# A change to a kernel

A Trainium2 kernel in raw Bass. Each change is traced through the code before it is run; then its result is given, and at the end why.

## The inputs

From the reference program:

~~~python
kernel_name = 'mk_seq_preln_d2_jaxref_r8_4d438c'
~~~

The reference program's inputs, by name, type and shape:

~~~text
L0_attn_query: float32 [8, 256, 256]
L0_attn_key: float32 [2, 256, 256]
L0_attn_value: float32 [2, 256, 256]
L0_attn_Wqkv: float32 [768, 256]
L0_attn_Wproj: float32 [256, 256]
L0_attn_bproj: float32 [256]
L0_ffn_select_weight: float32 [8, 256, 8]
L0_ffn_select_mean_diff: float32 [8, 256]
L0_ffn_imp_center: float32 [8]
L0_ffn_imp_slope: float32 [8]
L0_ffn_lora_update: float32 [8, 256, 8]
L0_ffn_lora_degen: float32 [8, 256, 8]
L0_ffn_bias_w: float32 [8, 256]
L0_ffn_debias_w: float32 [8, 256]
L1_attn_Wq: float32 [16, 256, 16]
L1_attn_bq: float32 [16, 16]
L1_attn_Wk: float32 [4, 256, 16]
L1_attn_bk: float32 [4, 16]
L1_attn_Wv: float32 [4, 256, 16]
L1_attn_bv: float32 [4, 16]
L1_ffn_router_w: float32 [32, 256]
L1_ffn_expert_bias: float32 [32]
L1_ffn_gate_w: float32 [32, 128, 256]
L1_ffn_up_w: float32 [32, 128, 256]
L1_ffn_down_w: float32 [32, 256, 128]
L1_ffn_shared_gate_w: float32 [128, 256]
L1_ffn_shared_up_w: float32 [128, 256]
L1_ffn_shared_down_w: float32 [256, 128]
~~~

## The kernel

This version passes the check below. Parts that the changes do not touch are left out, as marked.

~~~python
from contextlib import ExitStack
import numpy as np
import concourse.bass as bass
from concourse import mybir
ALU = mybir.AluOpType
ACT = mybir.ActivationFunctionType
AX = mybir.AxisListType
F32 = mybir.dt.float32
BF16 = mybir.dt.bfloat16
I32 = mybir.dt.int32
U32 = mybir.dt.uint32
P = 128
SEQS, SEQ, D = 8, 256, 256
TOKENS = SEQS * SEQ
TILES = TOKENS // P
KD = D // P
HEADS, HD = 16, 16
GROUPS = 4
CHUNK = 512
CHUNKS = TOKENS // CHUNK
CT = CHUNK // P
CS = SEQS // CHUNKS
QT = SEQ // P
VW = HD + 1
PARTS = 3
STACK = 6 * HD
# ... lines 27 to 31 left out
NSEL, SELW, LORA = 8, 8, 8
FW = NSEL * SELW + NSEL + NSEL * LORA
MW = NSEL * LORA + NSEL
EXPERTS, INNER, TOPK = 32, 128, 4
# ... lines 36 to 51 left out
JOB_BANKS = 8
SLOTS, RESTS = 8, 4
def front_jobs():
    jobs = [(0, "T0"), (0, "T1")]
    for c in range(CHUNKS):
        jobs += [(c, "Q0"), (c, "Q1"), (c, "K0"), (c, "K1")]
        if c + 1 < CHUNKS:
            jobs += [(c + 1, "T0"), (c + 1, "T1")]
        jobs += [(c, "V0"), (c, "V1")]
# ... lines 61 to 63 left out
UNITS_FROM = JOBS0.index((CHUNKS - 2, "V0"))
FRONT_UNITS = {UNITS_FROM + i: (2 * i, 2 * i + 1) for i in range(4)}
FIRST_MAXIMA = JOBS0.index((CHUNKS - 1, "K1"))
JOB_BANK = [job % JOB_BANKS if job < UNITS_FROM else 5 + (job - UNITS_FROM) % 3 for job in range(len(JOBS0))]
def same_bank(job):
    return max([j for j in range(job) if JOB_BANK[j] == JOB_BANK[job]], default=None)
def last_on(banks):
    return max(j for j in range(UNITS_FROM) if JOB_BANK[j] in banks)
WAVE = "ABCDEFGH"
# ... lines 73 to 86 stand in the diff
    [[(qt, h, 2, SEQ) for qt in range(QT)] for h in range(0, HEADS, 2)],
    [[(0, h + 4 * i, 4, P) for i in range(2)] for h in range(0, HEADS, 8)]
    + [[(1, h + 2 * i, 2, SEQ) for i in range(2)] for h in range(0, HEADS, 4)],
# ... lines 90 to 127 left out
RING_AT = [{use: n for n, use in enumerate(uses)} for uses in RING_USES]
def before_job(job, kinds):
    return len([j for j in JOBS0[:job] if j[1][0] in kinds])
def heads_of_kv(layer, h):
    return h if layer == 0 else h // (HEADS // GROUPS)
def two_block_kernel(nc, x_in, wqkv0, wproj, bproj, wffn, debias, wdown, center, slope,
                     wqkv1, bq1, bk1, bv1, router, ebias, wexp_in, out):
    ctx = ExitStack()
    with ctx:
        def sb(name, shape, dt=F32):
            return ctx.enter_context(nc.sbuf_tensor(name, shape, dt))
# ... lines 139 to 154 left out
        HALF_PARTS, RESTS_SIZE = SLOTS // 2 * PARTS * CHUNK // 2, RESTS * CHUNK
# ... lines 156 to 161 left out
        xnT0 = cut(arena, RING_AT_F + HALF_PARTS + RESTS_SIZE + CT * D, 2 * KD * CHUNK,
                   "p (b k t) -> p b k t", b=2, k=KD)
        xn1 = [cut(arena, NORMS_AT + i * CT * D, CT * D, "p (t d) -> p t d", t=CT) for i in range(3)]
# ... lines 165 to 170 stand in the diff
        wp = cut(attn_w, KD * 3 * D, KD * D, "p (k n) -> p k n", k=KD)
        w1 = cut(attn_w, KD * 4 * D, KD * (D + 2 * GROUPS * HD), "p (k n) -> p k n", k=KD)
        xbT = cut(attn_w, 2 * D, 2 * D, "p (b k t) -> p b k t", b=2, k=KD)
# ... lines 174 to 179 left out
        wf = cut(ffn_w, 0, KD * FW, "p (k f) -> p k f", k=KD)
        wdb = sb("wdb", [P, KD, NSEL])
        wd_all = sb("wd", [P, D])
# ... lines 183 to 190 stand in the diff
        identb = sb("identb", [P, P], BF16)
        ones = sb("ones", [P, P])
        mask_s = sb("mask_s", [P, P], BF16)
# ... lines 194 to 205 left out
        KS1_AT, KS1_C = ONE_AT + CHUNKS * STACK_C // 2, GROUPS * CHUNK // 2
        ks1 = [cut(arena, KS1_AT + c * KS1_C, KS1_C).bitcast(BF16).rearrange(stack, h=GROUPS)[0:ROWS]
               for c in range(CHUNKS)]
        qs, ks = (qs0, qs1), (ks0, ks1)
        v = [cut(arena, V_AT, TILES * HEADS * VW, "p (t h w) -> p t h w", t=TILES, h=HEADS),
             cut(arena, V1_AT, TILES * GROUPS * VW, "p (t h w) -> p t h w", t=TILES, h=GROUPS)]
        PARTS_AT = NORMS_AT + 8 * CT * D
        parts = part_slots((PARTS_AT, PARTS_AT + HALF_PARTS + RESTS_SIZE))
# ... lines 214 to 219 left out
        p_ring = [cut(exps, 0, P_RING * width, "p (r t) -> p r t", r=P_RING) for width in P_WIDTH]
# ... lines 221 to 233 left out
        ROW_AT = V1_AT + TILES * GROUPS * VW
# ... lines 235 to 252 left out
        width = sb("width", [P, CT])
# ... lines 254 to 261 left out
        after = cut(arena, SMALL, EXPERTS * EXPERTS, "p (e f) -> p e f", e=EXPERTS)
# ... lines 263 to 276 left out
        before = sb("before", [P, P], BF16)
# ... lines 278 to 294 left out
        banks = ctx.enter_context(nc.psum_tensor("banks", [P, 8 * 512], F32))
        bank = [cut(banks, 512 * i, 512) for i in range(8)]
        pair_bank = [cut(banks, 1024 * i, 1024) for i in range(2)]
        st_bank, pv_bank = bank[4:7], bank[7]
        scratch = [nc.dram_tensor(f"parts_dram{n}", [CHUNKS, PARTS, c, CHUNK], BF16, kind="Internal").ap()
                   for n, c in ((0, 2 * D), (1, D + GROUPS * HD))]
# ... lines 301 to 317 left out
        job_ready = [sem(f"job_ready{n}") for n in range(2)]
        mid_turned = sem("mid_turned")
        mid_done = sem("mid_done")
# ... lines 321 to 323 left out
        hi_ready = [sem(f"hi_ready{n}") for n in range(2)]
# ... lines 325 to 404 left out
        QK_ROWS = D + GROUPS * HD
# ... lines 406 to 410 left out
        def wide(row, n):
            return row.broadcast_to([P, n])
        def halves(w):
            return w.rearrange("(k p) n -> p k n", p=P)
# ... lines 415 to 421 left out
        FINITE = float(np.exp(np.float32(80.0)))
        WEIGHTS = [
            (wf[:, :, :], halves(wffn)), (wdb[:, :, :], halves(debias)),
# ... lines 425 to 431 stand in the diff
        def stack_chunk(eng, n, c):
            kv = HEADS if n == 0 else GROUPS
            for blk in range(6):
                rows = block_rows(blk)
                eng.dma_start(qs[n][c][rows, :, :].rearrange("d h t -> d (h t)"),
                              scratch[n][c, Q_PARTS[blk], 0:D, :].rearrange("(d h) t -> d (h t)", d=HD)
                              ).then_inc(stacked[n][c], 16)
                eng.dma_start(ks[n][c][rows, :, :].rearrange("d h t -> d (h t)"),
                              scratch[n][c, K_PARTS[blk], D:D + kv * HD, :].rearrange("(d h) t -> d (h t)", d=HD)
# ... lines 441 to 451 left out
        def mid_bank(job):
            return bank[(job - len(JOBS1)) % JOB_BANKS]
# ... lines 454 to 461 left out
        def added(k, t):
            return (TOPK - 1 - k) * len(DVE_TILES) + DVE_TILES.index(t) + 1
        def multiplied(k, t):
            return (TOPK - 1 - k) * len(PE_TILES) + PE_TILES.index(t) + 1
        def root_of(eng, step, j):
# ... lines 467 to 470 left out
            step(eng.tensor_scalar(y.bitcast(I32), s0.bitcast(I32), -0.5, float(0x5F3759DF), ALU.mult, ALU.add))
            for twice, once in ((-10 / 3, 5.0), (-640 / 27, 20480 / 81)):
                step(eng.tensor_tensor(t, s0, y, ALU.mult))
                step(eng.tensor_tensor(t, t, y, ALU.mult))
                step(eng.scalar_tensor_tensor(out=t, in0=t, scalar=twice, in1=t, op0=ALU.add, op1=ALU.mult))
                step(eng.scalar_tensor_tensor(out=y, in0=t, scalar=once, in1=y, op0=ALU.add, op1=ALU.mult))
# ... lines 477 to 480 left out
        def _(sp):
            xr = x_in.rearrange("(t p) d -> p t d", p=P)
            for c in range(CHUNKS):
                at = slice(c * CT, (c + 1) * CT)
                sp.dma_start(x_first[:, at, :], xr[:, at, :]).then_inc(part_loaded[c], 16)
                if c == 0:
                    sp.dma_start(w0[:, :, :], halves(wqkv0)).then_inc(qkv_loaded, 16)
            for dst, src in WEIGHTS:
                sp.dma_start(dst, src).then_inc(weights_loaded, 16)
# ... lines 490 to 516 left out
            sp.dma_start(x[:, :, :], xr).then_inc(x_loaded, 16)
            sp.dma_start(xs.rearrange("(e r) c -> r e c", e=EXPERTS)[0:P, :, :],
                         zero[:, 0:XW].unsqueeze(1).broadcast_to([P, EXPERTS, XW])).then_inc(xs_cleared, 16)
# ... lines 520 to 526 stand in the diff
                                 parts[j % SLOTS][0:rows]).then_inc(saved[1][j % SLOTS], 16)
            def stack_middle(c):
                wait_saved(sp, 1, range(3 * c, 3 * c + 3))
# ... lines 530 to 571 left out
            def starts_of(first, size):
                return nc.values_load_multi_w_load_instructions(
                    start_i[0:1, first:first + size] if isinstance(first, int) else start_i[0:1, bass.ds(first, size)],
                    engines=[mybir.EngineType.SP], min_val=0, max_val=EXPERTS * TOKENS - P,
                    skip_runtime_bounds_check_because="a block's first row lies in its expert's rows")[1]
# ... lines 577 to 608 left out
        def _(pool):
            pool.memset(ident[:, :], 0.0).then_inc(pool_step, 1)
# ... lines 611 to 615 left out
            pool.memset(width[:, :], float(D)).then_inc(constants_made, 1)
# ... lines 617 to 621 left out
            pool.memset(v[0][:, :, :, HD:VW], 1.0).then_inc(constants_made, 1)
# ... lines 623 to 625 left out
            pool.affine_select(out=ident[:, :], in_=ident[:, :], compare_op=ALU.not_equal, fill=1.0, base=0,
# ... lines 627 to 634 left out
            pool.tensor_copy(identb[:, :], ident[:, :]).then_inc(constants_made, 1)
# ... lines 636 to 655 left out
            pool.tensor_tensor(x[:, :, :], x[:, :, :], bpb[:, :].unsqueeze(1).broadcast_to([P, TILES, D]), ALU.add
                               ).then_inc(bias_added, 1)
            pool.wait_ge(divided[0], SEQS * QT)
            pool.memset(v[1][:, :, :, HD:VW], 1.0).then_inc(ones1_made, 1)
            def scale(stage, c):
                i = NORM_STAGES.index((stage, c))
# ... lines 662 to 665 left out
                if stage == "B":
                    then(pool.tensor_tensor(xx[:, at], rstd[:, at], rstd[:, at], ALU.mult))
                    then(pool.tensor_tensor(xx[:, at], xx[:, at], mv[:, at, 1], ALU.mult))
                    pool.tensor_tensor(xx[:, at], xx[:, at], width[:, :], ALU.mult).then_inc(squares_ready, 1)
            def scale_kept(c):
                at = slice(c * CT, (c + 1) * CT)
                pool.wait_ge(keep_found, c + 1)
                pool.wait_ge(norm_ready, NORM_STAGES.index(("B", c)) + 1)
                then(pool.tensor_tensor(row_scale[:, at], keep[c % 2][:, :], rstd[:, at], ALU.mult))
# ... lines 675 to 681 stand in the diff
                    pool.wait_ge(mid_ready[1], j + 1)
                    if rows < P:
                        pool.wait_ge(low_ready[1], j)
                    pool.tensor_tensor(parts[i][0:rows, 2, :], rest[0:rows, j % RESTS, :], parts[i][0:rows, 1, :],
                                       ALU.subtract).then_inc(low_ready[1], 1)
                pool.wait_ge(low_ready[1], j + 1)
            for tick in range(TICKS):
                for stage, c in wave(tick, "FBHD"):
                    if stage == "H":
# ... lines 691 to 749 left out
        def _(act):
            def front():
                def middle(j):
                    i = j % SLOTS
                    job = JOBS0.index(SPLIT0[j])
# ... lines 755 to 762 left out
                for job, (c, kind) in enumerate(JOBS0):
                    src = bank[JOB_BANK[job]]
                    if kind == "V1" and c + 2 < CHUNKS:
                        deviation(c + 2)
                    if kind[0] == "T":
                        act.wait_ge(job_ready[0], job + 1)
                        act.activation(xnT0[:, c % 2, int(kind[1]), :], src, ACT.Copy).then_inc(front_turned, 1)
                    elif kind[0] in "QK":
                        j = SPLIT0.index((c, kind))
# ... lines 772 to 774 left out
                        act.wait_ge(job_ready[0], job + 1)
                        act.activation(parts0[i][:, 0, :], src, ACT.Copy).then_inc(hi_ready[0], 1)
# ... lines 777 to 782 left out
            def turn_copy(c, kind, dst):
                job = JOBS1.index((c, kind))
                act.wait_ge(job_ready[1], job + 1)
                act.activation(dst, mid_bank(job)[0:dst.shape[0], :], ACT.Copy).then_inc(mid_turned, 1)
            def normalize(stage, c, dst, ready, gated):
                act.wait_ge(norm_ready, NORM_STAGES.index((stage, c)) + 1)
                if ready is xn1_ready and c >= 3:
                    act.wait_ge(job_ready[1], JOBS1.index((c - 3, "TC1")) + 1)
                for t in range(CT):
                    n = c * CT + t
                    act.activation(dst[:, t, :], x[:, n, :], ACT.Identity, bias=shift[:, n:n + 1],
# ... lines 794 to 796 left out
            def add_kept(c):
                act.wait_ge(keep_scaled, c + 1)
                for n in range(c * CT, (c + 1) * CT):
                    ins = act.activation(x[:, n, :], x[:, n, :], ACT.Identity, bias=row_shift[:, n:n + 1],
                                         scale=row_scale[:, n:n + 1])
                ins.then_inc(kept, 1)
            def gate_exp(c):
                act.wait_ge(logit_ready, c + 1)
# ... lines 805 to 811 stand in the diff
                    src = mid_bank(job)
                    if j >= SLOTS:
# ... lines 814 to 827 stand in the diff
                    act.activation(parts[j % SLOTS][0:rows, 1, :], rest[0:rows, j % RESTS, :],
                                   ACT.Copy).then_inc(mid_ready[1], 1)
            def copy_maxima(n, b):
# ... lines 831 to 842 left out
            def normalize_row(b, q):
                t = b * QT + q
                act.wait_ge(rows_scaled, b + 1)
                act.activation(xn4[:, t, 0:D], x[:, t, :], ACT.Identity, bias=shift[:, t:t + 1],
# ... lines 847 to 855 left out
            def soften(j):
# ... lines 857 to 860 left out
                act.activation(ln[:, 0:n, :], ex[:, 0:n, :], ACT.Ln, bias=1.0).then_inc(soft_ready, 1)
            def attention(n):
                if n:
                    copy_maxima(n, 0)
                for b in range(SEQS):
                    for s in range(HEADS):
# ... lines 867 to 870 left out
                        act.activation(p_ring[n][:, i % P_RING, :], st_bank[RING_AT[n]["s", b, s] % 3][:, 0:P_WIDTH[n]], ACT.Exp,
                                       scale=HD ** -0.5).then_inc(exp_ready[n], 1)
# ... lines 873 to 876 left out
                        if n and b and s in NORMS:
                            normalize_row(b - 1, NORMS.index(s))
# ... lines 879 to 890 left out
            for tick in range(TICKS):
                for stage, c in wave(tick, "HAEGC"):
                    if stage == "H":
# ... lines 894 to 896 left out
                    else:
                        for k in range(KD):
                            turn_copy(c, f"T{stage}{k}", turned["ACG".index(stage)][:, k, :])
                gated = dict(wave(tick, "D")).get("D")
                last_norm = [stage for stage, c in wave(tick, "FB")][-1:]
                for stage, c in wave(tick, "FBHE"):
                    if stage == "F":
                        normalize("F", c, xn2[c % 2], xn2_ready, gated if last_norm == ["F"] else None)
                    elif stage == "B":
                        normalize("B", c, xn1[c % 3], xn1_ready, gated)
                    elif stage == "H":
# ... lines 908 to 960 left out
            for k in range(TOPK - 1, -1, -1):
                for i, t in enumerate(PE_TILES):
                    act.activation(spread_w[:, k, i, :], ident[:, :], ACT.Copy, scale=pk[1][:, t, k:k + 1]
# ... lines 964 to 969 left out
        def _(pe):
            pe.wait_ge(constants_made, CONSTANTS)
            pe.wait_ge(qkv_loaded, 16)
            def front():
                for job, (c, kind) in enumerate(JOBS0):
                    b = bank[JOB_BANK[job]]
                    old = same_bank(job)
                    if old is not None:
                        if JOBS0[old][1][0] == "T":
                            pe.wait_ge(front_turned, before_job(old + 1, "T"))
                        else:
                            pe.wait_ge(front_done, before_job(old + 1, "QKV"))
                    m = int(kind[1])
                    if kind[0] == "T":
                        pe.wait_ge(xn_ready, (c + 1) * CT)
                        for t in range(CT):
                            ins = pe.transpose(b[:, t * P:(t + 1) * P], xn0[:, t, m * P:(m + 1) * P], ident[:, :])
                    elif kind[0] in "QK":
                        if kind == "Q0":
                            pe.wait_ge(front_turned, (c + 1) * KD)
                        col = (D if kind[0] == "K" else 0) + m * P
                        for k in range(KD):
                            ins = pe.matmul(b, w0[:, k, col:col + P], xnT0[:, c % 2, k, :],
# ... lines 993 to 999 left out
                    ins.then_inc(job_ready[0], 1)
# ... lines 1001 to 1007 left out
            def middle_bank(c, kind):
                job = JOBS1.index((c, kind))
                old = job - JOB_BANKS
                if old >= 0:
                    if JOBS1[old][1][0] == "T":
# ... lines 1013 to 1018 stand in the diff
                at = int(kind[2]) * P
                for t in range(CT):
                    ins = pe.transpose(dst[0:size, t * P:(t + 1) * P], rows[:, t, at:at + size], ident[:, :])
                ins.then_inc(job_ready[1], 1)
            def wait_turned(c, kind):
                pe.wait_ge(mid_turned, turned_upto(JOBS1.index((c, kind))))
            def by_tokens(c, kind, src, w, width):
                dst = middle_bank(c, kind)
                for t in range(2):
                    tok = (2 * int(kind[2]) + t) * P
                    for k in range(KD):
                        ins = pe.matmul(dst[:, t * width:(t + 1) * width], src[:, k, tok:tok + P], w[:, k, :],
                                        start=(k == 0), stop=(k == KD - 1))
                ins.then_inc(job_ready[1], 1)
            def out_project(c):
                wait_turned(c, "TA1")
                for i in range(2):
                    by_tokens(c, f"OP{i}", ctxT, wp, D)
# ... lines 1037 to 1040 left out
            def bring_down(c):
                wait_turned(c, "TM0")
                for i in range(2):
                    dst = middle_bank(c, f"DN{i}")
                    for t in range(2):
                        tok = (2 * i + t) * P
                        ins = pe.matmul(dst[:, t * D:(t + 1) * D], mT[c % 2][:, tok:tok + P], wd[:, :],
                                        start=True, stop=True)
# ... lines 1049 to 1068 stand in the diff
                pe.wait_ge(products_made, 1)
                for k in range(KD):
                    ins = pe.matmul(dst[:, 0:FW], ones[:, :], prod[:, k, :], start=(k == 0), stop=(k == KD - 1))
                ins.then_inc(job_ready[1], 1)
            def middle(tick):
                for stage, c in wave(tick, "FBHDAEGC"):
                    if stage == "F":
                        bring_down(c)
                    elif stage == "B":
                        out_project(c)
                    elif stage == "H":
# ... lines 1080 to 1151 left out
            def values(n, i):
# ... lines 1153 to 1156 left out
                col = r % 2 * SEQ
                for step in range(QT):
                    kt = step if n == 0 else 1 - step
                    for j in range(ROUND):
# ... lines 1161 to 1164 left out
                        if n == 0:
                            ins = pe.matmul(pv_bank[rows, col:col + SEQ], vals, p[:, kt * SEQ:(kt + 1) * SEQ],
                                            start=(kt == 0), stop=(kt == QT - 1))
                        elif kt == 1:
                            ins = pe.matmul(pv_bank[rows, col + P:col + SEQ], vals, p[:, SEQ:SEQ + P],
                                            start=True, stop=False, skip_group_check=True)
                        else:
                            ins = pe.matmul(pv_bank[rows, col:col + SEQ], vals, p[:, 0:SEQ],
                                            start=False, stop=True, skip_group_check=True)
                ins.then_inc(pv_ready[n], 1)
            def turn_back(n, b):
                pe.wait_ge(pvs_ready[n], (b + 1) * ROUNDS)
                for qt in range(QT):
                    wait_ring(n, ("t", b, qt))
                    dst = st_bank[RING_AT[n]["t", b, qt] % 3]
                    for grp in range(ROUNDS):
                        ins = pe.transpose(dst[:, grp * P:(grp + 1) * P],
                                           pvs[:, grp, qt * P:(qt + 1) * P], ident[:, :])
                    ins.then_inc(turned_back[n], 1)
            def turn_rows(b):
# ... lines 1185 to 1187 left out
                for k in range(KD):
                    for t in range(QT):
                        at = (k * QT + t) * P
                        ins = pe.transpose(dst[:, at:at + P], xn4[:, b * QT + t, k * P:(k + 1) * P], ident[:, :])
# ... lines 1192 to 1225 left out
            def spread():
                pe.wait_ge(values_made, 1)
                for i in range(4):
                    ins = pe.matmul(bank[6][:, i * P:i * P + BLOCKS], vec[:, i:i + 1].broadcast_to([P, P]),
                                    ident[:, 0:BLOCKS], start=True, stop=True)
# ... lines 1231 to 1250 left out
            def attention(n):
                for b, k in first_pairs(n):
                    pair(n, b, k)
                    if (b, k) == (0, len(PAIRS[n]) - 1):
                        pe.wait_ge(mid_done, done_upto(len(JOBS1)))
# ... lines 1256 to 1310 left out
            pe.wait_ge(mid_turned, turned_upto(len(JOBS1)))
            pe.wait_ge(mid_done, done_upto(len(JOBS1) - 5))
# ... lines 1313 to 1333 left out
            def turn_hidden(b, p):
                pe.wait_ge(hid_ready, b + 1)
                pe.transpose(bank[4 + p][:, 0:P], hid[:, p, :], ident[:, :]).then_inc(hid_turned, 1)
# ... lines 1337 to 1374 left out
            for i, t in enumerate(PE_TILES):
                pe.matmul(bank[i // 2][:, i % 2 * D:(i % 2 + 1) * D], ident[:, :], x[:, t, :], start=(i % 2 == 0),
# ... lines 1377 to 1384 left out
        def _(dve):
# ... lines 1386 to 1391 left out
            def front_norm(c):
# ... lines 1393 to 1401 left out
                dve.tensor_scalar(var[:, at], mv[:, at, 1], EPS, None, ALU.add).then_inc(var_ready[0], 1)
                dve.wait_ge(sd_ready, c + 1)
                step(0, dve.reciprocal(rstd[:, at], sd[:, at]))
                if c:
                    dve.wait_ge(job_ready[0], JOBS0.index((c - 1, "T1")) + 1)
# ... lines 1407 to 1409 left out
            def front():
                front_norm(0)
                front_norm(1)
                for job, (c, kind) in enumerate(JOBS0):
                    b = bank[JOB_BANK[job]]
                    if kind[0] in "QK":
                        j = SPLIT0.index((c, kind))
                        dve.wait_ge(hi_ready[0], j + 1)
# ... lines 1418 to 1421 left out
                    elif kind[0] == "V":
                        dve.wait_ge(job_ready[0], job + 1)
                        tile = c * CT + 2 * int(kind[1])
                        dve.tensor_copy(v[0][:, tile:tile + 2, :, 0:HD].rearrange("p t h d -> p (t h) d"),
                                        b.rearrange("p (a d) -> p a d", d=HD)).then_inc(front_done, 1)
# ... lines 1427 to 1430 left out
            def add_pairs(c, kinds):
                for i, kind in enumerate(kinds):
                    job = JOBS1.index((c, kind))
                    rows = x[:, c * CT + 2 * i:c * CT + 2 * i + 2, :]
                    dve.wait_ge(job_ready[1], job + 1)
                    dve.tensor_tensor(rows, rows, mid_bank(job).rearrange("p (t d) -> p t d", t=2), ALU.add
                                      ).then_inc(mid_done, 1)
            def statistics(c, last):
                at = slice(c * CT, (c + 1) * CT)
                dve.wait_ge(mid_done, done_upto(JOBS1.index((c, last))))
# ... lines 1441 to 1446 left out
                dve.tensor_scalar(var[:, at], mv[:, at, 1], EPS, None, ALU.add)
                dve.tensor_scalar(nmean[:, at], mv[:, at, 0], -1.0, None, ALU.mult).then_inc(var_ready[1], 1)
            def gate_inputs(c):
                for i in range(2):
                    job = JOBS1.index((c, f"SL{i}"))
                    dve.wait_ge(job_ready[1], job + 1)
                    dve.tensor_tensor(g[c % 2][:, 2 * i:2 * i + 2, :],
                                      mid_bank(job)[:, 0:2 * FW].rearrange("p (t f) -> p t f", t=2),
                                      constb[:, :].unsqueeze(1).broadcast_to([P, 2, FW]), ALU.subtract
                                      ).then_inc(mid_done, 1)
            def gate(c):
                p = c % 2
                a = NSEL * SELW
                wide = [P, CT, NSEL]
                s0, s1, s2, s3 = (t[:, :, :] for t in sc[p])
                def row(t):
                    return t[:, :].unsqueeze(2).broadcast_to(wide)
                def col(t):
                    return t[:, :].unsqueeze(1).broadcast_to(wide)
                dve.wait_ge(mid_done, done_upto(JOBS1.index((c, "SL1"))))
                dve.wait_ge(squares_ready, c + 1)
                dve.scalar_tensor_tensor(out=s2, in0=g[p][:, :, a:a + NSEL], scalar=-2.0,
                                         in1=row(xx[:, c * CT:(c + 1) * CT]), op0=ALU.mult, op1=ALU.add)
                step(1, dve.tensor_tensor(sq[p], g[p][:, :, 0:a], g[p][:, :, 0:a], ALU.mult))
                dve.reciprocal(s3, s2)
                step(1, dve.tensor_reduce(s0, sq[p].rearrange("p t (n s) -> p t n s", s=SELW), AX.X, ALU.add))
                step(1, dve.tensor_tensor(s1, s0, s3, ALU.mult))
                step(1, dve.tensor_tensor(s2, s1, col(cenb), ALU.subtract))
                dve.tensor_tensor(s3, s2, col(slob), ALU.mult).then_inc(logit_ready, 1)
                dve.wait_ge(gate_exp_ready, c + 1)
                step(1, dve.tensor_scalar(s2, s1, FINITE, 1.0, ALU.min, ALU.add))
                step(1, dve.reciprocal(s3, s2))
                step(1, dve.tensor_reduce(top[p][:, :], s3, AX.X, ALU.max))
                dve.tensor_scalar(keep[p][:, :], top[p][:, :], -1.0, 1.0, ALU.mult, ALU.add).then_inc(keep_found, 1)
                step(1, dve.tensor_tensor(s0, s3, row(top[p]), ALU.is_equal))
                step(1, dve.scalar_tensor_tensor(out=s1, in0=s0, scalar=-float(NSEL), in1=col(iota8),
                                                 op0=ALU.mult, op1=ALU.add))
                step(1, dve.tensor_reduce(least[p][:, :], s1, AX.X, ALU.min))
                step(1, dve.tensor_tensor(s2, s1, row(least[p]), ALU.is_equal))
                step(1, dve.tensor_tensor(mm[p][:, :, NSEL * LORA:MW], s2, row(top[p]), ALU.mult))
                by_rank = [P, CT, NSEL, LORA]
                dve.tensor_tensor(mm[p][:, :, 0:NSEL * LORA].rearrange("p t (n h) -> p t n h", h=LORA),
                                  g[p][:, :, a + NSEL:FW].rearrange("p t (n h) -> p t n h", h=LORA),
# ... lines 1490 to 1496 stand in the diff
                    rows = GROUPS * HD if kind == "K0" else P
# ... lines 1498 to 1515 stand in the diff
                ins.then_inc(moe_step, 1)
                dve.wait_ge(moe_step, moe_steps[0])
# ... lines 1518 to 1525 left out
            def shared_hidden(c):
# ... lines 1527 to 1531 left out
                dve.scalar_tensor_tensor(out=sh, in0=se, scalar=1.0, in1=su, op0=ALU.add, op1=ALU.mult
                                         ).then_inc(shid_ready, 1)
            def shared_add(c):
                for j in range(2):
                    dve.wait_ge(sdown_ready, 2 * c + j + 1)
                    xt = x[:, c * CT + 2 * j:c * CT + 2 * j + 2, :]
                    dve.tensor_tensor(xt, xt, bank[2 * (c % 2) + j][:, :].rearrange("p (t d) -> p t d", t=2), ALU.add
                                      ).then_inc(sdown_added, 1)
            rows, blocks, upto, over, these = (cnt[i] for i in range(5))
            def count_blocks():
# ... lines 1542 to 1544 left out
                then(dve.tensor_scalar(cnti[0][:, :], rows[:, :], float(P - 1), None, ALU.add))
# ... lines 1546 to 1550 left out
                then(dve.tensor_reduce(upto[:, :], after, AX.X, ALU.add))
                start, expert, fresh, end_row, nth, lead, total, raw, live = (vec[:, i:i + 1] for i in range(9))
                then(dve.tensor_scalar(over[:, :], upto[:, :], iota_p[:, 0:1], None, ALU.is_le))
                dve.tensor_reduce(raw, over[:, :], AX.X, ALU.add)
                then(dve.tensor_tensor(these[:, :], over[:, :], blocks[:, :], ALU.mult))
                then(dve.tensor_reduce(nth, these[:, :], AX.X, ALU.add))
# ... lines 1557 to 1559 left out
                then(dve.tensor_reduce(total, these[:, :], AX.X, ALU.add))
                then(dve.tensor_tensor(nth, iota_p[:, 0:1], nth, ALU.subtract))
                then(dve.tensor_scalar(nth, nth, float(P), None, ALU.mult))
                then(dve.tensor_scalar(lead, total, float(-P), 0.0, ALU.add, ALU.max))
# ... lines 1564 to 1568 left out
                dve.scalar_tensor_tensor(out=start, in0=expert, scalar=float(TOKENS), in1=lead, op0=ALU.mult, op1=ALU.add
                                         ).then_inc(values_made, 1)
            def place_blocks():
# ... lines 1572 to 1580 left out
                then(dve.tensor_scalar(trips_i[:, 0:1], upto[0:1, EXPERTS - 1:EXPERTS], float(3 - 4 * FEWEST), None, ALU.add))
# ... lines 1582 to 1584 left out
                then(dve.scalar_tensor_tensor(out=stored_i[:, 0:n].rearrange("p (k q) -> p k q", q=4),
                                              in0=upto[0:1, lowest:EXPERTS - 1].unsqueeze(2).broadcast_to(by_block), scalar=3.0,
                                              in1=iota32[0:1, 0:4].unsqueeze(1).broadcast_to(by_block),
                                              op0=ALU.add, op1=ALU.subtract))
                dve.tensor_scalar(stored_i[:, n:], stored_i[:, 0:n], 2, 4, ALU.logical_shift_right,
                                  ALU.logical_shift_left).then_inc(blocks_ready, 1)
            def pair(n, b, k):
                count = b * len(PAIRS[n]) + k
                src = pair_bank[count % 2]
                dve.wait_ge(unit_ready[n], count + 1)
                (qt, h0, nh, nk), (_, h1, _, _) = PAIRS[n][k]
                if n == 0:
                    out = mx[b % 2][:, :, h0:h0 + nh]
                    ins = dve.tensor_reduce(out, src.rearrange("p (q h k) -> p q h k", q=QT, k=nk), AX.X, ALU.max)
                else:
                    out = mx[b % 2][:, qt, h0:h0 + 2 * nh]
                    ins = dve.tensor_reduce(out, src.rearrange("p (h k) -> p h k", k=nk), AX.X, ALU.max)
# ... lines 1602 to 1609 left out
            def row_statistics(b):
# ... lines 1611 to 1617 left out
                dve.tensor_scalar(var[:, at], mv[:, at, 1], EPS, None, ALU.add)
                dve.tensor_scalar(nmean[:, at], mv[:, at, 0], -1.0, None, ALU.mult).then_inc(rows_var, 1)
            def read_logits(j):
                n = BATCHES[j][1] * QT
                dve.wait_ge(logits_ready, j + 1)
                src = st_bank[RING_AT[1]["l", j, 0] % 3][:, 0:n * EXPERTS].rearrange("p (t e) -> p t e", t=n)
                step(1, dve.tensor_copy(lg[:, 0:n, :], src))
                dve.scalar_tensor_tensor(out=soft[:, 0:n, :], in0=lg[:, 0:n, :], scalar=-1.0, in1=lg[:, 0:n, :],
                                         op0=ALU.mult, op1=ALU.min).then_inc(logits_read, 1)
            def add_soft(j):
                n = BATCHES[j][1] * QT
                dve.wait_ge(soft_ready, j + 1)
                step(1, dve.scalar_tensor_tensor(out=soft[:, 0:n, :], in0=lg[:, 0:n, :], scalar=0.0, in1=ln[:, 0:n, :],
                                                 op0=ALU.max, op1=ALU.add))
                root_of(dve, lambda ins: step(1, ins), j)
            def top_four(j):
# ... lines 1634 to 1636 left out
                step(1, dve.tensor_tensor(sbi[:, 0:n, :], sco[:, t0:t0 + n, :],
                                          ebb[:, :].unsqueeze(1).broadcast_to([P, n, EXPERTS]), ALU.add))
# ... lines 1639 to 1648 left out
            def pick_four(j):
# ... lines 1650 to 1655 left out
                with nc.allow_low_precision("sums of four zeros and ones"):
                    dve.tensor_reduce(chosen[:, at, :], pick[:, at, :, :].rearrange("p t k e -> p t e k"),
                                      AX.X, ALU.add).then_inc(chosen_ready, 1)
                if j == 0:
                    dve.wait_ge(tables_made, 3)
                dve.scalar_tensor_tensor(out=xn4[:, at, D:XW], in0=picked[:, at, :], scalar=TAG, in1=tok4[:, at, :],
                                         op0=ALU.mult, op1=ALU.add)
            def find_slots(j):
# ... lines 1664 to 1668 left out
                src = st_bank[RING_AT[1]["k", j, 0] % 3][:, 0:n * EXPERTS].rearrange("p (t e) -> p t e", t=n)
                ins = dve.scalar_tensor_tensor(out=slots_e[:, 0:n, :],
                                               in0=iota32[:, :].unsqueeze(1).broadcast_to([P, n, EXPERTS]),
                                               scalar=float(TOKENS), in1=src, op0=ALU.mult, op1=ALU.add)
# ... lines 1673 to 1676 left out
                step(1, dve.tensor_reduce(pk[1][:, at, :], part[:, 0:n, :, :], AX.X, ALU.add))
                dve.tensor_copy(slot[:, at, :], pk[1][:, at, :]).then_inc(slots_ready, 1)
            def divide(n, b):
                for qt in range(QT):
                    dve.wait_ge(turned_back[n], b * QT + qt + 1)
                    pv = st_bank[RING_AT[n]["t", b, qt] % 3].rearrange("p (h d) -> p h d", d=32)
                    step(n, dve.reciprocal(rec[:, qt, :], pv[:, :, HD]))
# ... lines 1684 to 1760 left out
            dve.wait_ge(job_ready[1], JOBS1.index((0, "CN0")) + 1)
            dve.tensor_copy(constb[:, :], mid_bank(JOBS1.index((0, "CN0")))[:, 0:FW]).then_inc(mid_done, 1)
            dve.wait_ge(bias_added, 1)
            for tick in range(TICKS):
                for stage, c in wave(tick, "FBHD"):
                    if stage == "F":
                        dve.wait_ge(kept, c + 1)
                        add_pairs(c, ("DN0", "DN1"))
                        statistics(c, "DN1")
                    elif stage == "B":
                        add_pairs(c, ("OP0", "OP1"))
                        statistics(c, "OP1")
                    elif stage == "H":
# ... lines 1774 to 1792 left out
            def hidden(b, p, again):
# ... lines 1794 to 1797 left out
                dve.scalar_tensor_tensor(out=hid[:, p, :], in0=ge[:, p, :], scalar=1.0, in1=gu[:, p, 1, :],
                                         op0=ALU.add, op1=ALU.mult).then_inc(hid_ready, 1)
# ... lines 1800 to 1826 left out
            def score_sum(t):
                dve.wait_ge(moe_step, moe_steps[0])
                moe_steps[0] += 1
                dve.tensor_reduce(pk[0][:, t, :], work[:, t, :, :], AX.X, ALU.add).then_inc(moe_step, 1)
# ... lines 1831 to 1839 left out
            then(dve.tensor_reduce(ps[0][:, :], pk[0][:, :, :], AX.X, ALU.add))
            then(dve.tensor_scalar(ps[1][:, :], ps[0][:, :], 1e-20, None, ALU.add))
# ... lines 1842 to 1855 left out
            for k in range(TOPK - 1, -1, -1):
                for t in DVE_TILES:
# ... lines 1858 to 1860 left out
                    dve.scalar_tensor_tensor(out=x[:, t, :], in0=yg[:, k, t, :], scalar=pk[1][:, t, k:k + 1],
                                             in1=x[:, t, :], op0=ALU.mult, op1=ALU.add).then_inc(y_added, 1)
_SHAPES = "inputs as laid out below"
def _layout(i):
    a = {n: np.asarray(v) for n, v in i.items()}
    qkv = a["L0_attn_Wqkv"].reshape(HEADS, 3, HD, D)
    qkv = np.concatenate([qkv[:, 0].transpose(2, 1, 0).reshape(D, D), qkv[:, 1].transpose(2, 1, 0).reshape(D, D),
                          qkv[:, 2].transpose(2, 0, 1).reshape(D, D)], axis=1)
    def by_dim(w):
        return w.transpose(1, 2, 0).reshape(w.shape[1], -1)
    def flat(w):
        return w.transpose(1, 0, 2).reshape(w.shape[1], -1)
    ffn = np.concatenate([flat(a["L0_ffn_select_weight"]), a["L0_ffn_select_mean_diff"].T,
                          flat(a["L0_ffn_lora_update"])], axis=1)
    down = np.concatenate([a["L0_ffn_lora_degen"].transpose(0, 2, 1).reshape(NSEL * LORA, D), a["L0_ffn_bias_w"]])
    qkv1 = np.concatenate([by_dim(a["L1_attn_Wq"]), by_dim(a["L1_attn_Wk"]), flat(a["L1_attn_Wv"])], axis=1)
    def halves(w):
        return w.reshape(w.shape[0], INNER, KD, P).transpose(0, 3, 2, 1)
    gate = np.concatenate([a["L1_ffn_gate_w"], a["L1_ffn_shared_gate_w"][None]])
    up = np.concatenate([a["L1_ffn_up_w"], a["L1_ffn_shared_up_w"][None]])
    dn = np.concatenate([a["L1_ffn_down_w"], a["L1_ffn_shared_down_w"][None]])
    gu = np.concatenate([halves(gate), halves(up)], axis=3).reshape(EXPERTS + 1, P, 2 * KD * INNER)
    experts = np.concatenate([gu, dn.transpose(0, 2, 1)], axis=2).transpose(1, 0, 2)
# ... lines 1884 to 1890 stand in the diff
    from concourse.bass_utils import run_bass_kernel_spmd
    nc = bacc.Bacc("TRN2", target_bir_lowering=False, num_devices=1)
    arrays, args = {}, []
# ... lines 1894 to 1901 left out
    return r.results[0]["out"].reshape(SEQS, SEQ, D)
~~~

## The check

Each version is built for the chip and then run in the instruction-level simulator with its race detector on. The run must end, and the outputs must be finite and agree with the reference within bounds. A version can fail by a data race, a semaphore race, a deadlock, NaN or inf, wrong values, a read of memory that it has not written, or a refusal by the build. The simulator fills memory that was never written with NaN and refuses most reads of bytes that still belong to an earlier tile.

## Change 1, to the kernel above

~~~diff
--- before.py
+++ after.py
@@ -73,14 +73,14 @@
 TICKS = CHUNKS + len(WAVE) - 1
 def wave(tick, order):
     return [(stage, tick - WAVE.index(stage)) for stage in order if 0 <= tick - WAVE.index(stage) < CHUNKS]
-STAGE_JOBS = {"F": ("DN0", "DN1"), "B": ("OP0", "OP1"), "H": ("Q0", "Q1", "K0", "V0"), "D": ("SL0", "SL1"),
+STAGE_JOBS = {"F": ("DN0", "DN1"), "B": ("OP0", "OP1"), "H": ("K0", "Q0", "Q1", "V0"), "D": ("SL0", "SL1"),
               "A": ("TA0", "TA1"), "E": ("TM0",), "G": ("TG0", "TG1"), "C": ("TC0", "TC1")}
 JOBS1 = [(c, kind) for tick in range(TICKS) for stage, c in wave(tick, "FBHDAEGC") for kind in STAGE_JOBS[stage]]
 JOBS1.insert(len(STAGE_JOBS["A"]), (0, "CN0"))
 SPLIT1 = [j for j in JOBS1 if j[1][0] in "QK"]
 NORM_STAGES = [at for tick in range(TICKS) for at in wave(tick, "FB")]
 def turned_upto(job):
-    return len([j for j in JOBS1[:job + 1] if j[1][0] == "T"])
+    return len([j for j in JOBS1[:job + 1] if j[1][0] in "TK"])
 def done_upto(job):
     return len([j for j in JOBS1[:job + 1] if j[1][0] != "T"])
 PAIRS = (
@@ -165,6 +165,7 @@
         xn2 = [cut(arena, NORMS_AT + (3 + i) * CT * D, CT * D, "p (t d) -> p t d", t=CT) for i in range(2)]
         turned = [cut(arena, NORMS_AT + (5 + i) * CT * D, KD * CHUNK, "p (k t) -> p k t", k=KD) for i in range(3)]
         ctxT, x1T, x2T = turned
+        kvT = ctxT
         xnT4 = cut(arena, SPLITS_AT, KD * TOKENS, "p (k t) -> p k t", k=KD)
         attn_w = sb("attn_w", [P, KD * (3 * D + D + D + 2 * GROUPS * HD)])
         w0 = cut(attn_w, 0, KD * 3 * D, "p (k n) -> p k n", k=KD)
@@ -183,8 +184,7 @@
         wd = wd_all[0:MW, :]
         bpb = sb("bpb", [P, D])
         bq = sb("bq", [P, KD])
-        bk = sb("bk", [GROUPS * HD, 1])
-        bvb = sb("bvb", [P, GROUPS * HD])
+        bkv = sb("bkv", [2 * GROUPS * HD, 1])
         cenb = sb("cenb", [P, NSEL])
         slob = sb("slob", [P, NSEL])
         ident = sb("ident", [P, P])
@@ -425,7 +425,8 @@
             (wp[:, :, :], halves(wproj)), (wd, wdown), (bpb[:, :], wide(bproj, D)),
             (cenb[:, :], wide(center, NSEL)), (slob[:, :], wide(slope, NSEL)),
             (wr[:, :, :], halves(router)), (ebb[:, :], wide(ebias, EXPERTS)),
-            (w1[:, :, :], halves(wqkv1)), (bq[:, :], bq1), (bk[:, :], bk1), (bvb[:, :], wide(bv1, GROUPS * HD)),
+            (w1[:, :, :], halves(wqkv1)), (bq[:, :], bq1), (bkv[0:GROUPS * HD, :], bk1),
+            (bkv[GROUPS * HD:2 * GROUPS * HD, :], bv1),
         ]
         def block_rows(blk):
             return slice(STACK // 3 + blk, STACK, 4) if blk < 4 else slice(blk - 4, STACK // 3, 2)
@@ -520,7 +521,7 @@
             def save_middle(c):
                 for j in range(3 * c, 3 * c + 3):
                     kind = SPLIT1[j][1]
-                    row = (0, P, D)[("Q0", "Q1", "K0").index(kind)]
+                    row = (D, 0, P)[("K0", "Q0", "Q1").index(kind)]
                     rows = GROUPS * HD if kind == "K0" else P
                     sp.wait_ge(low_ready[1], j + 1)
                     sp.dma_start(scratch[1][c, :, row:row + rows, :].rearrange("a r t -> r a t"),
@@ -675,7 +676,7 @@
                 pool.tensor_tensor(row_shift[:, at], keep[c % 2][:, :], shift[:, at], ALU.mult)
                 pool.tensor_tensor(row_scale[:, at], row_scale[:, at], ones[:, 0:CT], ALU.add).then_inc(keep_scaled, 1)
             def low(c):
-                for kind in ("Q0", "Q1", "K0"):
+                for kind in ("K0", "Q0", "Q1"):
                     j = SPLIT1.index((c, kind))
                     i = j % SLOTS
                     rows = GROUPS * HD if kind == "K0" else P
@@ -805,7 +806,7 @@
                 act.activation(sc[c % 2][1][:, :, :], sc[c % 2][3][:, :, :], ACT.Exp, scale=-1.0
                                ).then_inc(gate_exp_ready, 1)
             def high(c):
-                for kind in ("Q0", "Q1", "K0"):
+                for kind in ("K0", "Q0", "Q1"):
                     j = SPLIT1.index((c, kind))
                     i = j % SLOTS
                     job = JOBS1.index((c, kind))
@@ -814,14 +815,17 @@
                         wait_saved(act, 1, [j - SLOTS])
                     act.wait_ge(job_ready[1], job + 1)
                     if kind == "K0":
-                        ins = act.activation(parts[i][0:GROUPS * HD, 0, :], src[0:GROUPS * HD, :],
-                                             ACT.Identity, bias=bk[:, :])
+                        act.activation(parts[i][0:GROUPS * HD, 0, :], src[0:GROUPS * HD, :],
+                                       ACT.Identity, bias=bkv[0:GROUPS * HD, :]).then_inc(hi_ready[1], 1)
+                        if c >= 2:
+                            act.wait_ge(job_ready[1], JOBS1.index((c - 2, "V0")) + 1)
+                        act.activation(kvT[:, c % 2, :], src[:, :], ACT.Identity, bias=bkv[:, :]).then_inc(mid_turned, 1)
                     else:
                         m = int(kind[1])
-                        ins = act.activation(parts[i][:, 0, :], src[:, :], ACT.Identity, bias=bq[:, m:m + 1])
-                    ins.then_inc(hi_ready[1], 1)
+                        act.activation(parts[i][:, 0, :], src[:, :], ACT.Identity, bias=bq[:, m:m + 1]
+                                       ).then_inc(hi_ready[1], 1)
             def middle(c):
-                for kind in ("Q0", "Q1", "K0"):
+                for kind in ("K0", "Q0", "Q1"):
                     j = SPLIT1.index((c, kind))
                     rows = GROUPS * HD if kind == "K0" else P
                     act.wait_ge(mid_done, done_upto(JOBS1.index((c, kind))))
@@ -1013,6 +1017,8 @@
                         pe.wait_ge(mid_turned, turned_upto(old))
                     else:
                         pe.wait_ge(mid_done, done_upto(old))
+                    if JOBS1[old][1] == "K0":
+                        pe.wait_ge(mid_turned, turned_upto(old))
                 return mid_bank(job)
             def turn(c, kind, rows, size=P):
                 dst = middle_bank(c, kind)
@@ -1049,20 +1055,17 @@
                     ins.then_inc(job_ready[1], 1)
             def project(c):
                 wait_turned(c, "TG1")
-                for kind in ("Q0", "Q1", "K0"):
+                for kind in ("K0", "Q0", "Q1"):
                     b = middle_bank(c, kind)
                     col = (D if kind[0] == "K" else 0) + int(kind[1]) * P
-                    rows = GROUPS * HD if kind == "K0" else P
                     for k in range(KD):
-                        ins = pe.matmul(b[0:rows, :], w1[:, k, col:col + rows], x2T[:, k, :],
+                        ins = pe.matmul(b[:, :], w1[:, k, col:col + P], x2T[:, k, :],
                                         start=(k == 0), stop=(k == KD - 1))
                     ins.then_inc(job_ready[1], 1)
                 b = middle_bank(c, "V0")
-                width = GROUPS * HD
+                wait_turned(c, "K0")
                 for t in range(CT):
-                    for k in range(KD):
-                        ins = pe.matmul(b[:, t * width:(t + 1) * width], x2T[:, k, t * P:(t + 1) * P],
-                                        w1[:, k, D + width:D + 2 * width], start=(k == 0), stop=(k == KD - 1))
+                    ins = pe.transpose(b[:, t * P:(t + 1) * P], kvT[:, c % 2, t * P:(t + 1) * P], ident[:, :])
                 ins.then_inc(job_ready[1], 1)
             def gate_constant():
                 dst = middle_bank(0, "CN0")
@@ -1490,7 +1493,7 @@
                                   mm[p][:, :, NSEL * LORA:MW].unsqueeze(3).broadcast_to(by_rank), ALU.mult
                                   ).then_inc(selected, 1)
             def project(c):
-                for kind in ("Q0", "Q1", "K0"):
+                for kind in ("K0", "Q0", "Q1"):
                     job = JOBS1.index((c, kind))
                     j = SPLIT1.index((c, kind))
                     i = j % SLOTS
@@ -1498,18 +1501,15 @@
                     dve.wait_ge(hi_ready[1], j + 1)
                     if j >= RESTS:
                         dve.wait_ge(low_ready[1], j - RESTS + 1)
-                    bias = bk[:, :] if kind == "K0" else bq[:, int(kind[1]):int(kind[1]) + 1]
+                    bias = bkv[0:rows, :] if kind == "K0" else bq[:, int(kind[1]):int(kind[1]) + 1]
                     dve.scalar_tensor_tensor(out=rest[0:rows, j % RESTS, :], in0=mid_bank(job)[0:rows, :], scalar=bias,
                                              in1=parts[i][0:rows, 0, :], op0=ALU.add, op1=ALU.subtract
                                              ).then_inc(mid_done, 1)
                 width = GROUPS * HD
                 job = JOBS1.index((c, "V0"))
                 dve.wait_ge(job_ready[1], job + 1)
-                src = mid_bank(job)[:, 0:CT * width].rearrange("p (t h d) -> p t h d", t=CT, d=HD)
-                for t in range(CT):
-                    ins = dve.tensor_tensor(v[1][:, c * CT + t, :, 0:HD], src[:, t],
-                                            bvb[:, :].rearrange("p (h d) -> p h d", d=HD), ALU.add)
-                ins.then_inc(mid_done, 1)
+                src = mid_bank(job).rearrange("p (t a d) -> p t a d", t=CT, d=HD)[:, :, width // HD:2 * width // HD, :]
+                dve.tensor_copy(v[1][:, c * CT:(c + 1) * CT, :, 0:HD], src).then_inc(mid_done, 1)
             moe_steps = [0]
             def then(ins):
                 moe_steps[0] += 1
@@ -1884,7 +1884,7 @@
     return [a["L0_attn_query"].reshape(TOKENS, D), qkv, a["L0_attn_Wproj"].T, a["L0_attn_bproj"].reshape(1, D),
             ffn, a["L0_ffn_debias_w"].T, down, a["L0_ffn_imp_center"].reshape(1, NSEL),
             a["L0_ffn_imp_slope"].reshape(1, NSEL), qkv1, a["L1_attn_bq"].T.reshape(KD, P).T,
-            a["L1_attn_bk"].T.reshape(GROUPS * HD, 1), a["L1_attn_bv"].reshape(1, GROUPS * HD),
+            a["L1_attn_bk"].T.reshape(GROUPS * HD, 1), a["L1_attn_bv"].reshape(GROUPS * HD, 1),
             a["L1_ffn_router_w"].T, a["L1_ffn_expert_bias"].reshape(1, EXPERTS), experts]
 def kernel(**inputs):
     import concourse.bacc as bacc
~~~

### Trace

1. The diff, hunk by hunk.
 - `STAGE_JOBS["H"]` becomes K0, Q0, Q1, V0. `turned_upto` now counts kinds starting with T or K.
 - `kvT = ctxT`: a second name for `turned[0]`, [128, 2, 512].
 - `bk`, `bvb` give way to `bkv` [128, 1], filled by two DMAs.
 - `save_middle`, Pool `low`, and ACT `high` and `middle` take the new order, with row offsets (D, 0, P).
 - `high` adds a second K0 activation into `kvT`, incrementing `mid_turned`.
 - `middle_bank` adds a `mid_turned` wait when the old job is K0.
 - PE `project`: K0 has 128 output rows; V0 becomes four transposes of `kvT`.
 - DVE `project`: bias from `bkv`; V0 becomes one copy.
 - `_layout`: bv becomes (64, 1).

2. Do job numbers still match issue order? PE issues K0, Q0, Q1, V0, the table's order, each with one `job_ready[1]` increment. SPLIT1 is K0, Q0, Q1 per chunk, so chunk 0 has j = 0, 1, 2 and chunk 3 has 9, 10, 11. ACT, DVE, Pool and SP loops all use that order. DVE increments `mid_done` for K0, Q0, Q1, V0 in turn, and `done_upto` counts all four. The counts agree.

3. Do `mid_turned` increments arrive in the order `turned_upto` assumes? ACT walks `wave(tick, "HAEGC")`; JOBS1 walks "FBHDAEGC". F, B and D hold no T or K jobs, and H precedes A, E, G, C in both. The call under ACT's H is left out, but `high` waits on current-chunk jobs and fits there. In tick 7 the jobs counted are K0(0), TM0(3), TG0(1), TG1(1). ACT is strict FIFO per the Trainium skill's PSUM page, and each of these is incremented on an ACT instruction. No other engine increments the semaphore in the printed lines.

4. Can the new wait form a cycle? PE V0 does `wait_turned(c, "K0")`. ACT reaches that increment after `job_ready[1]` for K0, and for c >= 2 after V0 of c-2. PE has issued both before V0(c). The K0 slot also needs `wait_saved` for j-8: c = 3 has j = 9, needing j = 1, saved from chunk 0. Nothing there waits for V0(3). No cycle.

5. Is `ctxT` still live when `kvT` overwrites it? CHUNKS = 4, TICKS = 11. A runs in ticks 0 to 3, and B reads `ctxT` in ticks 1 to 4; H starts in tick 7. ACT writes `kvT[:, 0, :]` after the K0(0) increment, which follows OP1(3) in PE order, and matmuls complete in program order. Slot reuse at c = 2 carries `act.wait_ge(job_ready[1], JOBS1.index((c - 2, "V0")) + 1)`. The turned buffers fill NORMS_AT + 5·1024 to 8·1024, just below PARTS_AT. Whether a left-out arena cut covers this region in ticks 7 to 10 cannot be read here.

6. Values of V. `flat` and `by_dim` make w1 columns 256:320 K and 320:384 V in (h d) order. The K0 matmul uses columns 256:384, so PSUM rows 64:128 are V. The second activation adds `bkv[:, :]`, whose upper half is bv in the same order. The transpose puts tokens on partitions; for tile t the V columns are t·128+64 to t·128+127. The DVE view has t = 4, a = 8, d = 16; slice 4:8 gives [128, 4, 4, 16], matching `v[1][:, c*4:c*4+4, :, 0:16]`. The Q and K columns are unchanged. The values stand.

7. New bytes and operands. WEIGHTS keeps its entry count, two for two, so a total of 16 per entry is unchanged. `bkv` 0:64 and 64:128 are both loaded. The (64, 1) array suits the [64, 1] destination. ACT writes all 128 `kvT` rows before PE reads them, and the K0 matmul writes all 128 PSUM rows. ACT and DVE may both read PSUM. Operands are legal.

8. Bank reuse. When the bank's old job is K0, PE waits `mid_done` and also `mid_turned`, covering the second ACT read. At the end, chunk 3's K0, Q0, Q1, V0 lie in banks 4 to 7, and `done_upto(len(JOBS1) - 5)` still leaves exactly those four out. PE waits for all `mid_turned`, and before the ring banks for all `mid_done`. Covered.

9. Pool `low`: K0 now precedes Q0. Can a short K0 and a long Q0 increment out of order? K0 uses cores 0 to 3, and those same cores must finish K0 before their Q0 share. The GPSIMD page says a core begins N+1 after its share of N, so Q0 completes later. Before K0 of the next chunk, the closing wait has reached 3c+3. The order holds.

10. Is K0's bank read by two engines at once? ACT's first activation increments `hi_ready[1]`; its second reads the same bank over 128 partitions. DVE waits only `hi_ready[1] >= j + 1`, then reads rows 0:64 of that bank. Nothing orders these reads. For c = 0, DVE has no further wait, so overlap is possible. The bytes do not change, so no read-write race exists. The Trainium skill's PSUM page, however, says even ACT and DVE reads of one bank and quadrant collide on silicon. Whether the simulator rejects read against read is not settled by the code. This suspicion stays open as a hardware hazard, with no wrong value in a memory-accurate run.

11. Weighing. Order, counts, slots, values and bank rewriting all close. The riskiest new write is `kvT` over `ctxT`, closed by the `job_ready[1]` wait on K0. The remaining fault candidate is the unordered read pair of step 10, which would count as B if read-read bank conflicts are checked. A race detector ordinarily needs a write, so a pass is the more likely forecast.

Verdict before the run: it passes the check (chance of passing: 66 in 100).

### Result

The version failed with a data race.

~~~text
PsumBankConflict: PSUM bank conflict (core 0): DVE READ(banks) and the earlier Activation READ(banks) both use PSUM bank 7, partitions 0-31, and nothing orders them: the earlier instruction is Activation instruction #275 and engine DVE is only synchronized with Activation instructions through #274.
Prior Instruction I-1974 : ACT Activation out=[dt.float32@arena_set+29696:[[45312, 128], [1, 512]]] in=[dt.float32@banks_set+3584:[[4096, 128], [1, 512]], dt.float32@bkv_set:[[1, 128], [1, 1]], 1, 0] func=ActivationFunctionType.Identity  update:S[mid_turned]++1
Current Instruction I-7946 : DVE TensorScalarPtr wait:S[hi_ready1]>=1 out=[dt.float32@arena_set+35840:[[45312, 64], [1, 512]]] in=[dt.float32@banks_set+3584:[[4096, 64], [1, 512]], dt.float32@bkv_set:[[1, 64], [1, 1]], dt.bfloat16@arena_set+65536:[[90624, 64], [1, 512]]] op0=AluOpType.add reverse0=False op1=AluOpType.subtract reverse1=False apply_transpose=False is_tensor_scalar_addr=False is_scalar_tensor_tensor=True is_tensor_tensor_scan=False negate_second_output=False  update:S[mid_done]++1
~~~

## Trying a fix

Step 10 found it: Activation #275, the `kvT` copy, and DVE's K0 `rest` instruction both read PSUM bank 7, partitions 0-31, while `hi_ready1` >= 1 covers Activation only through #274. DVE must also wait for the copy's own `mid_turned` increment.

~~~diff
--- before.py
+++ after.py
@@ -1500,4 +1500,6 @@
                     rows = GROUPS * HD if kind == "K0" else P
                     dve.wait_ge(hi_ready[1], j + 1)
+                    if kind == "K0":
+                        dve.wait_ge(mid_turned, turned_upto(job))
                     if j >= RESTS:
                         dve.wait_ge(low_ready[1], j - RESTS + 1)
~~~

`turned_upto(job)` counts through this K0, and ACT increments `mid_turned` in job order, so the DVE read now follows the second ACT read. That ACT instruction needs at most V0 of c - 2, which needs nothing from DVE's K0 of c, so no cycle arises. Q0, Q1 and V0 have one reader or a complete `hi_ready` wait. What remains is a hidden arena overlap under `kvT` or a refused operand, and both look unlikely. Chance of passing: 87 in 100.

The patched version passed the check.

The run confirms a cure: DVE's K0 read now follows both ACT reads, though the patched version was not run on a chip. "DVE must also wait" is too strong: issuing the `kvT` copy before the K0 activation that increments `hi_ready[1]` would also put both ACT reads behind DVE's existing wait. "needs at most V0 of c - 2" omits K0's own `job_ready[1]` and, for late slots, `wait_saved`, both already behind `hi_ready[1]`. The order of `mid_turned` rests partly on ACT's left-out H call.

## Why change 1 failed

The deciding rule is that two engines may not use one PSUM bank and quadrant unordered, reads included. It comes from the message and from the Trainium skill's PSUM page. Before the change, K0 had one ACT read, and `hi_ready[1]` rode on it.

A chip could be harmed: that page measured such overlapping ScalarE and VectorE reads raising `PSUM_COLLISION` and mostly returning wrong data. This kernel on a chip: not run.

The trace in hindsight. Step 10 named the pair, then set it aside because "The bytes do not change, so no read-write race exists", and step 11 leaned on "A race detector ordinarily needs a write". Step 10 cited the PSUM rule against read pairs in its next sentence, but step 11 let the ordinary notion of a race outweigh it. The run shows that the check enforces the rule and counts the conflict as a data race, so a failure was the better forecast.

Step 10's "no wrong value in a memory-accurate run" speaks only of simulated values; on the chip the page reports wrong data in colliding reads.

Step 8 is right that bank reuse is "Covered", but that concerns only PE's next write. PE's `mid_turned` wait in `middle_bank` did nothing for DVE's read; the patched version gives DVE a wait of its own.

To carry over. When a change adds an access of a PSUM bank on one engine, check that it is ordered with every other engine's access of that bank and quadrant. A wait that covers only an earlier access does not do this, and reads count too, because ScalarE and VectorE reads collide even with no write.
